# A change to a kernel

A Trainium2 kernel in raw Bass for eight cores. Each change is traced through the code before it is run; then its result is given, and at the end why.

## The inputs

The reference program's inputs, by name, type and shape, before any split over the cores:

~~~text
x: float32 [2, 2048, 512]
ctx_768: float32 [2, 77, 384]
L0_xattn_norm_g: float32 [512]
L0_xattn_norm_b: float32 [512]
L0_xattn_tnorm_g: float32 [384]
L0_xattn_tnorm_b: float32 [384]
L0_xattn_Wq: float32 [512, 512]
L0_xattn_bq: float32 [512]
L0_xattn_Wk: float32 [384, 512]
L0_xattn_bk: float32 [512]
L0_xattn_Wv: float32 [384, 512]
L0_xattn_bv: float32 [512]
L0_ffn_U1: float32 [512, 128]
L0_ffn_V1: float32 [128, 2048]
L0_ffn_b1: float32 [2048]
L0_ffn_U2: float32 [2048, 128]
L0_ffn_V2: float32 [128, 512]
L0_ffn_b2: float32 [512]
~~~

## The kernel

This version passes the check below.

~~~python
from contextlib import ExitStack
import numpy as np
import concourse.bass as bass
from concourse import mybir
ALU = mybir.AluOpType
ACT = mybir.ActivationFunctionType
AX = mybir.AxisListType
F32 = mybir.dt.float32
F32R = mybir.dt.float32r
P = 128
CORES = 8
EPS = 1e-5
HEADS = 16
DMA = 16
VECS = (("ng", 4), ("nb", 4), ("tg", 3), ("tb", 3), ("bq", 4), ("bk", 4), ("b1", 16))
def xattn_ffn(nc, x, ctx, vecs, rows, Wq, Wk, Wv, U1, V1, U2, V2, out):
    TB, D = x.shape
    N, L = ctx.shape
    F = V1.shape[1]
    RANK = V2.shape[0]
    HD = D // HEADS
    DC, LC, FC, TT = D // P, L // P, F // P, TB // P
    J = P // HD
    G = HEADS // J
    TH = TB // 2
    FP = FC // 2
    SCALE = float(HD) ** -0.5
    RING = 3
    HOLD = 3
    assert TB == 512 and D == 512 and RANK == P and J == 4 and DC == G
    with ExitStack() as stack:
        def sb(name, shape, dt=F32):
            return stack.enter_context(nc.sbuf_tensor(name, shape, dt))
        def sem(name):
            return stack.enter_context(nc.semaphore(name))
        xs = sb("xs", [P, TT, D])
        xn = sb("xn", [P, TT, D])
        x1 = sb("x1", [P, TT, D])
        xt = sb("xt", [P, DC, TB])
        wq = sb("wq", [P, G, DC * P])
        wk = sb("wk", [P, LC, D])
        wv = sb("wv", [P, LC, D])
        u1 = sb("u1", [P, DC, RANK])
        u1_chunks = sb("u1_chunks", [P, RANK])
        v1 = sb("v1", [P, F])
        u2 = sb("u2", [P, FC, RANK])
        v2 = sb("v2", [P, D])
        qh = sb("qh", [P, G, TB], F32R)
        ql = sb("ql", [P, G, TB], F32R)
        kf = sb("kf", [P, G, N])
        kbd = sb("kbd", [P, G, J * N], F32R)
        kh = sb("kh", [P, G, N], F32R)
        kl = sb("kl", [P, G, N], F32R)
        c_raw = sb("c_raw", [N, L])
        c_nrm = sb("c_nrm", [N, L])
        c_t = sb("c_t", [P, LC, N])
        vs = sb("vs", [N, D])
        ones = sb("ones", [N, G, HD])
        w = sb("w", [N, 2, HEADS, TH])
        yt = sb("yt", [P, 2, G, TH])
        mid = sb("mid", [P, 2, TB], F32R)
        mid2 = sb("mid2", [P, TB])
        hs = sb("hs", [P, HOLD, 2, 2 * TH], F32R)
        v1s = sb("v1s", [P, 2, F], F32R)
        u2s = sb("u2s", [P, 2, FC, RANK], F32R)
        row_v = sb("row_v", [N, D])
        row_o = sb("row_o", [P, D])
        vec = sb("vec", [P, sum(n for _, n in VECS)])
        ident = sb("ident", [P, P])
        select_raw = sb("select_raw", [P, G])
        mhalf = sb("mhalf", [P, 2])
        inv_d = sb("inv_d", [P, 1])
        bks = sb("bks", [P, G])
        table = sb("table", [P, 1])
        mneg = sb("mneg", [P, TT, P])
        mneg_t = sb("mneg_t", [P, TB], F32R)
        select = sb("select", [P, G, N], F32R)
        rinv = sb("rinv", [P, TT, HEADS])
        cst = sb("cst", [N, 6]); cmv = sb("cmv", [N, 2]); cvar = sb("cvar", [N, 1]); crs = sb("crs", [N, 1])
        st1 = sb("st1", [P, TT, 6]); mv1 = sb("mv1", [P, TT, 2]); var1 = sb("var1", [P, TT]); rs1 = sb("rs1", [P, TT])
        st2 = sb("st2", [P, TT, 6]); mv2 = sb("mv2", [P, TT, 2]); var2 = sb("var2", [P, TT]); rs2 = sb("rs2", [P, TT])
        y = xn
        x1b = xn
        x1t = xt
        sums = wk[:, 0, :].rearrange("p (a t) -> p a t", a=2)
        p_sb, mid_f = wk[:, 1, :], wk[:, 2, :]
        h = wv[:, 0:2, :]
        xo = xs
        col, at = {}, 0
        for name, n in VECS:
            col[name] = vec[:, at:at + n]
            at += n
        quad = stack.enter_context(nc.psum_tensor("quad", [P, J, 512], F32))
        high = [stack.enter_context(nc.psum_tensor(f"bank{i}", [P, 512], F32))[:] for i in range(J, 8)]
        bank = [quad[:, i, :] for i in range(J)] + high
        ctx_bank, key_bank, val_bank, mean_bank = bank[5], bank[4], bank[6], bank[5]
        turn_bank = [bank[0:2], bank[4:6]]
        q_bank = [[bank[6], bank[7], bank[6], bank[7]], [bank[7]] * G]
        max_bank = bank[0:4]
        turned_max = bank[0]
        y_bank = [[bank[4], bank[5]], [bank[0], bank[1]]]
        sum_bank = [bank[6], bank[2]]
        yb_bank = [[bank[4], bank[5]], [bank[3], bank[0]]]
        back_bank = [[bank[6], bank[4]], [bank[1], bank[0]]]
        p_bank = [bank[5], bank[1]]
        rsb_bank = [bank[6], bank[3]]
        h_bank = [bank[4], bank[7], bank[5]]
        u2_bank = [bank[6], bank[2]]
        out_bank = [bank[3], bank[0], bank[1], bank[6]]
        ctx_in = sem("ctx_in"); vec_in = sem("vec_in"); rowv_in = sem("rowv_in"); rowo_in = sem("rowo_in")
        x_in = [sem(f"x_in{t}") for t in range(TT)]
        wq_in = [sem(f"wq_in{g}") for g in range(G)]
        wk_in = [sem(f"wk_in{c}") for c in range(LC)]
        wv_in = sem("wv_in"); u1_in = sem("u1_in"); v1_in = sem("v1_in"); u2_in = sem("u2_in"); v2_in = sem("v2_in")
        out_done = sem("out_done")
        consts = sem("consts"); ident_done = sem("ident_done"); zeroed = sem("zeroed"); ones_done = sem("ones_done")
        select_sum = sem("select_sum"); select_done = sem("select_done")
        ctx_step = sem("ctx_step"); ctx_rstd = sem("ctx_rstd"); ctx_norm = sem("ctx_norm")
        ct_full = sem("ct_full"); ct_done = sem("ct_done")
        st1_done = sem("st1_done"); mv1_done = sem("mv1_done"); ln1_var = sem("ln1_var"); ln1_rstd = sem("ln1_rstd")
        norm_done = sem("norm_done"); xt_full = sem("xt_full"); xt_act = sem("xt_act"); xt_dve = sem("xt_dve")
        k_full = sem("k_full"); bks_done = sem("bks_done"); kf_done = sem("kf_done")
        kh_done = sem("kh_done"); kbd_dve = sem("kbd_dve"); kbd_act = sem("kbd_act"); kl_done = sem("kl_done")
        v_full = sem("v_full"); v_done = sem("v_done")
        u1_sum = sem("u1_sum"); mean_full = sem("mean_full"); u1_done = sem("u1_done")
        q_full = sem("q_full"); q_hi = sem("q_hi"); q_lo = sem("q_lo")
        max_full = sem("max_full"); max_done = sem("max_done"); mt_full = sem("mt_full"); mt_done = sem("mt_done")
        sc_full = sem("sc_full"); exp_done = sem("exp_done")
        y_full = sem("y_full"); sum_full = sem("sum_full"); yt_done = sem("yt_done"); sums_done = sem("sums_done")
        sb_full = sem("sb_full"); yb_full = sem("yb_full"); rinv_done = sem("rinv_done"); div_done = sem("div_done")
        x1_done = sem("x1_done"); st2_done = sem("st2_done"); mv2_done = sem("mv2_done")
        ln2_var = sem("ln2_var"); ln2_rstd = sem("ln2_rstd"); rsb_full = sem("rsb_full")
        back_full = sem("back_full"); x1t_done = sem("x1t_done")
        p_full = sem("p_full"); p_copy = sem("p_copy"); mid_f_done = sem("mid_f_done"); mid_hi = sem("mid_hi")
        mid_done = sem("mid_done")
        v1_hi = sem("v1_hi"); v1_lo = sem("v1_lo"); u2_hi = sem("u2_hi"); u2_lo = sem("u2_lo")
        h_full = sem("h_full"); gelu_done = sem("gelu_done"); h_hi_act = sem("h_hi_act"); h_hi_dve = sem("h_hi_dve")
        h_lo = sem("h_lo"); h_used = sem("h_used")
        mid2_done = sem("mid2_done"); x1b_done = sem("x1b_done"); out_full = sem("out_full"); out_sum = sem("out_sum")
        def half_cols(half):
            return slice(TH * half, TH * (half + 1))
        def tile_cols(t):
            return slice(P * t, P * (t + 1))
        block = stack.enter_context(nc.Block())
        @block.sync
        def _(sp):
            sp.dma_start(c_raw[:], ctx).then_inc(ctx_in, DMA)
            for t in range(2):
                sp.dma_start(xs[:, t, :], x[P * t:P * (t + 1), :]).then_inc(x_in[t], DMA)
            sp.dma_start(vec[:], vecs).then_inc(vec_in, DMA)
            for c in range(LC):
                sp.dma_start(wk[:, c, :], Wk[:, c, :]).then_inc(wk_in[c], DMA)
            for g in range(G):
                sp.dma_start(wq[:, g, :], Wq[g]).then_inc(wq_in[g], DMA)
            for t in range(2, TT):
                sp.dma_start(xs[:, t, :], x[P * t:P * (t + 1), :]).then_inc(x_in[t], DMA)
            sp.dma_start(wv[:], Wv).then_inc(wv_in, DMA)
            sp.dma_start(row_v[:], rows[:, 0:D].to_broadcast([N, D])).then_inc(rowv_in, DMA)
            sp.dma_start(u1[:], U1).then_inc(u1_in, DMA)
            sp.dma_start(v1[:], V1).then_inc(v1_in, DMA)
            sp.dma_start(u2[:], U2).then_inc(u2_in, DMA)
            sp.dma_start(v2[:], V2).then_inc(v2_in, DMA)
            sp.dma_start(row_o[:], rows[:, D:2 * D].to_broadcast([P, D])).then_inc(rowo_in, DMA)
            for t in range(TT):
                sp.wait_ge(out_sum, t + 1)
                sp.dma_start(out[P * t:P * (t + 1), :], xo[:, t, :]).then_inc(out_done, DMA)
            sp.wait_ge(out_done, DMA * TT)
        @block.tensor
        def _(pe):
            def warm_up(n):
                for _ in range(n):
                    pe.matmul(key_bank[:, 0:P], ident[:], ident[:], start=True, stop=True)
            def turn(t):
                half, i = divmod(t, 2)
                pe.wait_ge(norm_done, t + 1)
                if t == 2:
                    pe.wait_ge(ct_done, LC)
                    pe.wait_ge(kf_done, 1)
                for c in range(DC):
                    o = turn_bank[half][c // 2]
                    at = TH * (c % 2) + P * i
                    mm = pe.transpose(o[:, at:at + P], xn[:, t, P * c:P * (c + 1)], ident[:])
                    if i == 1 and c % 2 == 1:
                        mm.then_inc(xt_full, 1)
            def keys(c):
                pe.wait_ge(wk_in[c], DMA)
                pe.wait_ge(ct_done, c + 1)
                for g in range(G):
                    mm = pe.matmul(key_bank[:, N * g:N * (g + 1)], wk[:, c, P * g:P * (g + 1)], c_t[:, c, :],
                                   start=(c == 0 and g == 0), stop=(c == LC - 1 and g == G - 1))
                if c == LC - 1:
                    mm.then_inc(k_full, 1)
            def values(c):
                if c == 0:
                    pe.wait_ge(wv_in, DMA)
                    pe.wait_ge(q_lo, G - 1)
                mm = pe.matmul(val_bank[0:N, :], c_t[:, c, :], wv[:, c, :], start=(c == 0), stop=(c == LC - 1))
                if c == LC - 1:
                    mm.then_inc(v_full, 1)
            def mean_u1():
                pe.wait_ge(u1_sum, 1)
                pe.wait_ge(xt_dve, 4)
                pe.matmul(mean_bank[:, 0:RANK], inv_d[:].to_broadcast([P, P]), u1_chunks[:], start=True,
                          stop=True).then_inc(mean_full, 1)
            def project_q(half, g):
                o = q_bank[half][g]
                n = G * half + g
                if half == 0:
                    pe.wait_ge(wq_in[g], DMA)
                if half == 0 and g >= 2:
                    pe.wait_ge(q_lo, n - 1)
                if half == 1:
                    pe.wait_ge(q_lo, n)
                for i, c in enumerate((0, 2, 1, 3)):
                    if g == 0:
                        pe.wait_ge(xt_dve if c >= 2 else xt_act, 2 * half + i // 2 + 1)
                    mm = pe.matmul(o[:, 0:TH], wq[:, g, P * c:P * (c + 1)], xt[:, c, half_cols(half)],
                                   start=(i == 0), stop=(i == DC - 1))
                mm.then_inc(q_full, 1)
            def max_pass(half, g):
                n = G * half + g
                pe.wait_ge(q_hi, n + 1)
                if n == 0:
                    pe.wait_ge(kbd_dve, 2)
                    pe.wait_ge(kbd_act, 2)
                if half == 1 and g == 0:
                    pe.wait_ge(exp_done, G)
                for k in range(2):
                    t, s = 2 * half + k, 2 * g + k
                    if s >= 4:
                        pe.wait_ge(max_done, 2 * G * half + s - 3)
                    pe.matmul(max_bank[s % 4][:, 0:J * N], qh[:, g, tile_cols(t)], kbd[:, g, :],
                              start=True, stop=True).then_inc(max_full, 1)
            def turn_max(half):
                pe.wait_ge(max_done, 2 * G * (half + 1))
                for k in range(2):
                    mm = pe.transpose(turned_max[:, P * k:P * (k + 1)], mneg[:, 2 * half + k, :], ident[:])
                mm.then_inc(mt_full, 1)
            def scores(half, pair):
                if half or pair:
                    pe.wait_ge(exp_done, G * half + 2 * pair)
                if pair == 0:
                    pe.wait_ge(mt_done, half + 1)
                    pe.wait_ge(q_lo, G * half + G)
                if half == 0 and pair == 0:
                    pe.wait_ge(select_done, 1)
                    pe.wait_ge(kl_done, 1)
                tokens = half_cols(half)
                for i in range(2):
                    g = 2 * pair + i
                    at = slice(TH * i, TH * (i + 1))
                    for j in range(J):
                        r = slice(HD * j, HD * (j + 1))
                        pe.matmul(quad[0:N, j, at], kbd[r, g, N * j:N * (j + 1)], qh[r, g, tokens], start=True, stop=False)
                    for j in range(J):
                        r = slice(HD * j, HD * (j + 1))
                        pe.matmul(quad[0:N, j, at], kl[r, g, :], qh[r, g, tokens], start=False, stop=False)
                    for j in range(J):
                        r = slice(HD * j, HD * (j + 1))
                        pe.matmul(quad[0:N, j, at], kbd[r, g, N * j:N * (j + 1)], ql[r, g, tokens], start=False, stop=False)
                    for j in range(J):
                        r = slice(HD * j, HD * (j + 1))
                        mm = pe.matmul(quad[0:N, j, at], select[r, g, :], mneg_t[r, tokens], start=False, stop=True)
                mm.then_inc(sc_full, 1)
            def weights_values(half, g):
                pe.wait_ge(exp_done, G * half + (g + 1 if half == 0 else G))
                if half == 0 and g == 0:
                    pe.wait_ge(v_done, 1)
                    pe.wait_ge(ones_done, G)
                    pe.wait_ge(u1_done, 1)
                at = slice(TH * (g % 2), TH * (g % 2 + 1))
                for j in range(J):
                    hd = J * g + j
                    mm = pe.matmul(y_bank[half][g // 2][HD * j:HD * (j + 1), at], vs[:, HD * hd:HD * (hd + 1)],
                                   w[:, half, hd, :], start=True, stop=True)
                if g % 2:
                    mm.then_inc(y_full, 1)
                for j in range(J):
                    hd = J * g + j
                    mm = pe.matmul(sum_bank[half][HD * j:HD * (j + 1), 0:TH], ones[:, g, :], w[:, half, hd, :],
                                   start=(g == 0), stop=(g == G - 1))
                if g == G - 1:
                    mm.then_inc(sum_full, 1)
            def turn_y(half):
                pe.wait_ge(sums_done, half + 1)
                for k in range(2):
                    mm = pe.transpose(sum_bank[half][:, P * k:P * (k + 1)], sums[:, half, P * k:P * (k + 1)], ident[:])
                mm.then_inc(sb_full, 1)
                pe.wait_ge(yt_done, 2 * half + 2)
                for k in range(2):
                    for g in range(G):
                        mm = pe.transpose(yb_bank[half][k][:, P * g:P * (g + 1)], yt[:, half, g, P * k:P * (k + 1)],
                                          ident[:])
                    mm.then_inc(yb_full, 1)
            def turn_back(t):
                half, k = divmod(t, 2)
                pe.wait_ge(x1_done, t + 1)
                if t == 0:
                    pe.wait_ge(rinv_done, 2)
                for c in range(DC):
                    mm = pe.transpose(back_bank[half][k][:, P * c:P * (c + 1)], x1[:, t, P * c:P * (c + 1)], ident[:])
                mm.then_inc(back_full, 1)
            def down1(half):
                pe.wait_ge(x1t_done, 2 * half + 2)
                if half == 0:
                    pe.wait_ge(u1_done, 1)
                for c in range(DC):
                    mm = pe.matmul(p_bank[half][:, 0:TH], u1[:, c, :], x1t[:, c, half_cols(half)],
                                   start=(c == 0), stop=(c == DC - 1))
                mm.then_inc(p_full, 1)
            def spread_rstd(half):
                pe.wait_ge(ln2_rstd, half + 1)
                for k in range(2):
                    t = 2 * half + k
                    mm = pe.matmul(rsb_bank[half][:, P * k:P * (k + 1)], rs2[:, t:t + 1].to_broadcast([P, P]), ident[:],
                                   start=True, stop=True)
                mm.then_inc(rsb_full, 1)
            def hidden(half, pair):
                n = FP * half + pair
                if pair == 0:
                    pe.wait_ge(mid_hi, half + 1)
                if n == 0:
                    pe.wait_ge(v1_lo, 4)
                if n == 1:
                    pe.wait_ge(q_lo, 2 * G)
                if n == 2:
                    pe.wait_ge(mid_done, 1)
                if n >= RING:
                    pe.wait_ge(gelu_done, 2 * (n + 1 - RING))
                for i in range(2):
                    cols = slice(P * (2 * pair + i), P * (2 * pair + i + 1))
                    o = h_bank[n % RING][:, TH * i:TH * (i + 1)]
                    pe.matmul(o, v1s[:, 0, cols], mid[:, 0, half_cols(half)], start=True, stop=False)
                    pe.matmul(o, v1s[:, 1, cols], mid[:, 0, half_cols(half)], start=False, stop=False)
                    if pair == 0:
                        pe.wait_ge(mid_done, half + 1)
                    mm = pe.matmul(o, v1s[:, 0, cols], mid[:, 1, half_cols(half)], start=False, stop=True)
                mm.then_inc(h_full, 1)
            def down2(half, pair):
                n = FP * half + pair
                if half == 0:
                    pe.wait_ge(h_hi_act, pair + 1)
                else:
                    pe.wait_ge(h_hi_dve, pair + 1)
                if n == 0:
                    pe.wait_ge(u2_lo, 4)
                o = u2_bank[half][:, 0:TH]
                for i in range(2):
                    f = 2 * pair + i
                    for part in range(2):
                        pe.matmul(o, u2s[:, part, f, :], hs[:, n % HOLD, 0, TH * i:TH * (i + 1)],
                                  start=(f == 0 and part == 0), stop=False)
                pe.wait_ge(h_lo, n + 1)
                for i in range(2):
                    f = 2 * pair + i
                    mm = pe.matmul(o, u2s[:, 0, f, :], hs[:, n % HOLD, 1, TH * i:TH * (i + 1)],
                                   start=False, stop=(f == FC - 1))
                mm.then_inc(h_used, 1)
            def up2(t):
                pe.wait_ge(mid2_done, t + 1)
                if t == 0:
                    pe.wait_ge(v2_in, DMA)
                    pe.wait_ge(mid_done, 2)
                if t == 3:
                    pe.wait_ge(mid2_done, 2)
                pe.matmul(out_bank[t][:], mid2[:, tile_cols(t)], v2[:], start=True, stop=True).then_inc(out_full, 1)
            pe.wait_ge(ident_done, 1)
            warm_up(9)
            pe.wait_ge(ctx_norm, 1)
            for c in range(LC):
                mm = pe.transpose(ctx_bank[:, N * c:N * (c + 1)], c_nrm[:, P * c:P * (c + 1)], ident[0:N, 0:N])
            mm.then_inc(ct_full, 1)
            warm_up(2)
            turn(0)
            keys(0)
            turn(1)
            keys(1)
            keys(2)
            project_q(0, 0)
            project_q(0, 1)
            max_pass(0, 0)
            project_q(0, 2)
            max_pass(0, 1)
            project_q(0, 3)
            max_pass(0, 2)
            turn(2)
            turn(3)
            max_pass(0, 3)
            values(0)
            values(1)
            turn_max(0)
            values(2)
            scores(0, 0)
            project_q(1, 0)
            scores(0, 1)
            mean_u1()
            project_q(1, 1)
            for g in range(G):
                weights_values(0, g)
            project_q(1, 2)
            max_pass(1, 0)
            turn_y(0)
            max_pass(1, 1)
            project_q(1, 3)
            turn_back(0)
            max_pass(1, 2)
            turn_back(1)
            max_pass(1, 3)
            down1(0)
            spread_rstd(0)
            turn_max(1)
            scores(1, 0)
            hidden(0, 0)
            scores(1, 1)
            hidden(0, 1)
            hidden(0, 2)
            for g in range(G):
                weights_values(1, g)
            down2(0, 0)
            hidden(0, 3)
            turn_y(1)
            for pair in range(1, FP):
                down2(0, pair)
                if pair + RING < FP:
                    hidden(0, pair + RING)
                if pair == 3:
                    turn_back(2)
                if pair == 4:
                    turn_back(3)
                if pair == 5:
                    down1(1)
                    spread_rstd(1)
            for pair in range(RING):
                hidden(1, pair)
            for pair in range(FP):
                down2(1, pair)
                if pair == 1:
                    up2(0)
                    up2(1)
                if pair + RING < FP:
                    hidden(1, pair + RING)
            up2(2)
            up2(3)
        @block.scalar
        def _(act):
            def turned(half):
                act.wait_ge(xt_full, 2 * half + 1)
                for c in range(2):
                    act.activation(xt[:, c, half_cols(half)], turn_bank[half][0][:, TH * c:TH * (c + 1)], ACT.Identity,
                                   bias=col["nb"][:, c:c + 1], scale=col["ng"][:, c:c + 1]).then_inc(xt_act, 1)
            def query(half, g):
                act.wait_ge(q_full, G * half + g + 1)
                act.activation(qh[:, g, half_cols(half)], q_bank[half][g][:, 0:TH], ACT.Identity,
                               bias=col["bq"][:, g:g + 1]).then_inc(q_hi, 1)
            def exponent(half, g):
                act.wait_ge(sc_full, 2 * half + g // 2 + 1)
                act.activation(w[:, half, J * g:J * (g + 1), :], quad[0:N, :, TH * (g % 2):TH * (g % 2 + 1)],
                               ACT.Exp).then_inc(exp_done, 1)
            def lift(half, i):
                act.wait_ge(y_full, 2 * half + i + 1)
                act.activation(yt[:, half, 2 * i:2 * i + 2, :], y_bank[half][i][:].rearrange("p (g t) -> p g t", g=2),
                               ACT.Copy).then_inc(yt_done, 1)
            def turned_back(t):
                half, k = divmod(t, 2)
                act.wait_ge(back_full, t + 1)
                act.activation(x1t[:, :, tile_cols(t)], back_bank[half][k][:].rearrange("p (c t) -> p c t", c=DC),
                               ACT.Copy).then_inc(x1t_done, 1)
            def copy_p(half):
                act.wait_ge(p_full, half + 1)
                act.activation(p_sb[:, half_cols(half)], p_bank[half][:, 0:TH], ACT.Copy).then_inc(p_copy, 1)
            def weight_hi(part):
                cols = slice(D * part, D * (part + 1))
                act.wait_ge(v1_in, DMA)
                act.activation(v1s[:, 0, cols], v1[:, cols], ACT.Copy).then_inc(v1_hi, 1)
            def weight2_hi(part):
                four = slice(4 * part, 4 * (part + 1))
                act.wait_ge(u2_in, DMA)
                act.activation(u2s[:, 0, four, :], u2[:, four, :], ACT.Copy).then_inc(u2_hi, 1)
            def gelu(half, pair):
                n = FP * half + pair
                act.wait_ge(h_full, n + 1)
                if n >= 2:
                    act.wait_ge(h_lo, n - 1)
                for i in range(2):
                    f = 2 * pair + i
                    act.activation(h[:, n % 2, TH * i:TH * (i + 1)], h_bank[n % RING][:, TH * i:TH * (i + 1)],
                                   ACT.Gelu_apprx_tanh, bias=col["b1"][:, f:f + 1]).then_inc(gelu_done, 1)
            def round_h(pair):
                act.wait_ge(gelu_done, 2 * pair + 2)
                if pair >= HOLD:
                    act.wait_ge(h_used, pair + 1 - HOLD)
                act.activation(hs[:, pair % HOLD, 0, :], h[:, pair % 2, :], ACT.Copy).then_inc(h_hi_act, 1)
            act.wait_ge(consts, 1)
            act.activation(table[:], mhalf[:, 0:1], ACT.Exp)
            act.wait_ge(vec_in, DMA)
            act.wait_ge(ct_full, 1)
            for c in range(LC):
                act.activation(c_t[:, c, :], ctx_bank[:, N * c:N * (c + 1)], ACT.Identity, bias=col["tb"][:, c:c + 1],
                               scale=col["tg"][:, c:c + 1]).then_inc(ct_done, 1)
            turned(0)
            act.wait_ge(kh_done, 1)
            act.wait_ge(zeroed, 1)
            for j in range(2, J):
                act.activation(kbd[HD * j:HD * (j + 1), :, N * j:N * (j + 1)], kh[HD * j:HD * (j + 1), :, :],
                               ACT.Copy).then_inc(kbd_act, 1)
            for g in range(G):
                query(0, g)
            turned(1)
            weight_hi(0)
            weight_hi(1)
            exponent(0, 0)
            exponent(0, 1)
            query(1, 0)
            weight_hi(2)
            exponent(0, 2)
            exponent(0, 3)
            weight_hi(3)
            query(1, 1)
            lift(0, 0)
            lift(0, 1)
            weight2_hi(0)
            weight2_hi(1)
            query(1, 2)
            weight2_hi(2)
            weight2_hi(3)
            query(1, 3)
            turned_back(0)
            turned_back(1)
            copy_p(0)
            for g in range(G):
                exponent(1, g)
            act.activation(table[:], mhalf[:, 0:1], ACT.Gelu_apprx_tanh)
            gelu(0, 0)
            round_h(0)
            lift(1, 0)
            gelu(0, 1)
            lift(1, 1)
            round_h(1)
            for pair in range(2, FP):
                gelu(0, pair)
                round_h(pair)
                if pair == 4:
                    turned_back(2)
                if pair == 5:
                    turned_back(3)
                if pair == 6:
                    copy_p(1)
            for pair in range(FP):
                gelu(1, pair)
        @block.vector
        def _(dve):
            def stats1(t):
                dve.wait_ge(x_in[t], DMA)
                dve.bn_stats(st1[:, t, :], xs[:, t, :]).then_inc(st1_done, 1)
            def variance1(half):
                two = slice(2 * half, 2 * half + 2)
                for t in (2 * half, 2 * half + 1):
                    dve.wait_ge(st1_done, t + 1)
                    dve.bn_aggr(mv1[:, t, :], st1[:, t, :]).then_inc(mv1_done, 1)
                dve.wait_ge(mv1_done, 2 * half + 2)
                dve.tensor_scalar(var1[:, two], mv1[:, two, 1], 1.0 + EPS, EPS * EPS, ALU.mult, ALU.add).then_inc(ln1_var, 1)
            def normalise(half):
                dve.wait_ge(ln1_rstd, half + 1)
                for t in (2 * half, 2 * half + 1):
                    dve.tensor_scalar(xn[:, t, :], xs[:, t, :], mv1[:, t, 0:1], rs1[:, t:t + 1], ALU.subtract,
                                      ALU.mult).then_inc(norm_done, 1)
            def turned(half):
                dve.wait_ge(xt_full, 2 * half + 2)
                for c in range(2, DC):
                    dve.tensor_scalar(xt[:, c, half_cols(half)], turn_bank[half][1][:, TH * (c - 2):TH * (c - 1)],
                                      col["ng"][:, c:c + 1], col["nb"][:, c:c + 1], ALU.mult, ALU.add).then_inc(xt_dve, 1)
            def query_lo(half, g):
                n = G * half + g
                dve.wait_ge(q_hi, n + 1)
                dve.scalar_tensor_tensor(out=ql[:, g, half_cols(half)], in0=q_bank[half][g][:, 0:TH],
                                         scalar=col["bq"][:, g:g + 1], in1=qh[:, g, half_cols(half)], op0=ALU.add,
                                         op1=ALU.subtract).then_inc(q_lo, 1)
            def reduce_max(half, g):
                for k in range(2):
                    t, s = 2 * half + k, 2 * g + k
                    dve.wait_ge(max_full, 2 * G * half + s + 1)
                    dve.tensor_reduce(mneg[:, t, g:g + HD * (J - 1) + 1:HD],
                                      max_bank[s % 4][:, 0:J * N].rearrange("p (j n) -> p j n", j=J), AX.X, ALU.max,
                                      negate=True).then_inc(max_done, 1)
            def turned_max_copy(half):
                dve.wait_ge(mt_full, half + 1)
                dve.tensor_copy(mneg_t[:, half_cols(half)], turned_max[:, 0:TH]).then_inc(mt_done, 1)
            def sums_copy(half):
                dve.wait_ge(sum_full, half + 1)
                dve.tensor_copy(sums[:, half, :], sum_bank[half][:, 0:TH]).then_inc(sums_done, 1)
            def invert(half):
                dve.wait_ge(sb_full, half + 1)
                for k in range(2):
                    dve.reciprocal(rinv[:, 2 * half + k, :].rearrange("p (g j) -> p g j", j=J),
                                   sum_bank[half][:, P * k:P * (k + 1)].rearrange("p (j i) -> p i j", j=J)[:, 0:G, :]).then_inc(rinv_done, 1)
            def divide(t):
                half, k = divmod(t, 2)
                dve.wait_ge(rinv_done, t + 1)
                dve.wait_ge(yb_full, t + 1)
                dve.tensor_tensor(y[:, t, :].rearrange("p (h d) -> p h d", d=HD),
                                  yb_bank[half][k][:].rearrange("p (h d) -> p h d", d=HD),
                                  rinv[:, t, :].unsqueeze(2).to_broadcast([P, HEADS, HD]), ALU.mult).then_inc(div_done, 1)
            def residual(t):
                dve.wait_ge(div_done, t + 1)
                dve.tensor_tensor(x1[:, t, :], xs[:, t, :], y[:, t, :], ALU.add).then_inc(x1_done, 1)
            def stats2(t):
                dve.wait_ge(x1_done, t + 1)
                dve.bn_stats(st2[:, t, :], x1[:, t, :]).then_inc(st2_done, 1)
            def variance2(half):
                two = slice(2 * half, 2 * half + 2)
                for t in (2 * half, 2 * half + 1):
                    dve.wait_ge(st2_done, t + 1)
                    dve.bn_aggr(mv2[:, t, :], st2[:, t, :]).then_inc(mv2_done, 1)
                dve.wait_ge(mv2_done, 2 * half + 2)
                dve.tensor_scalar(var2[:, two], mv2[:, two, 1], EPS, None, ALU.add).then_inc(ln2_var, 1)
            def middle(half):
                cols = half_cols(half)
                dve.wait_ge(p_copy, half + 1)
                dve.wait_ge(rsb_full, half + 1)
                dve.tensor_tensor(mid_f[:, cols], rsb_bank[half][:, 0:TH], p_sb[:, cols], ALU.mult).then_inc(mid_f_done, 1)
                dve.wait_ge(mid_f_done, half + 1)
                dve.tensor_copy(mid[:, 0, cols], mid_f[:, cols]).then_inc(mid_hi, 1)
                dve.wait_ge(mid_hi, half + 1)
                dve.tensor_tensor(mid[:, 1, cols], mid_f[:, cols], mid[:, 0, cols], ALU.subtract).then_inc(mid_done, 1)
            def split(half, pair):
                n = FP * half + pair
                if half == 0:
                    dve.wait_ge(h_hi_act, pair + 1)
                else:
                    dve.wait_ge(gelu_done, 2 * n + 2)
                    dve.wait_ge(h_used, n + 1 - HOLD)
                    dve.tensor_copy(hs[:, n % HOLD, 0, :], h[:, n % 2, :]).then_inc(h_hi_dve, 1)
                    dve.wait_ge(h_hi_dve, pair + 1)
                dve.tensor_tensor(hs[:, n % HOLD, 1, :], h[:, n % 2, :], hs[:, n % HOLD, 0, :],
                                  ALU.subtract).then_inc(h_lo, 1)
            def middle2(t):
                half = t // 2
                dve.wait_ge(h_used, FP * (half + 1))
                at = P * (t % 2)
                dve.tensor_copy(mid2[:, tile_cols(t)], u2_bank[half][:, at:at + P]).then_inc(mid2_done, 1)
            def result(t):
                dve.wait_ge(x1b_done, t + 1)
                dve.wait_ge(out_full, t + 1)
                dve.tensor_tensor(xo[:, t, :], out_bank[t][:], x1b[:, t, :], ALU.add).then_inc(out_sum, 1)
            dve.wait_ge(ident_done, 1)
            dve.tensor_reduce(select_raw[:], ident[:].rearrange("p (j i) -> p i j", j=J)[:, 0:G, :], AX.X,
                              ALU.add).then_inc(select_sum, 1)
            dve.wait_ge(ctx_in, DMA)
            dve.bn_stats(cst[:], c_raw[:]).then_inc(ctx_step, 1)
            stats1(0)
            dve.wait_ge(ctx_step, 1)
            dve.bn_aggr(cmv[:], cst[:]).then_inc(ctx_step, 1)
            dve.wait_ge(ctx_step, 2)
            dve.tensor_scalar(cvar[:], cmv[:, 1:2], EPS, None, ALU.add).then_inc(ctx_step, 1)
            stats1(1)
            variance1(0)
            dve.wait_ge(ctx_rstd, 1)
            dve.tensor_scalar(c_nrm[:], c_raw[:], cmv[:, 0:1], crs[:], ALU.subtract, ALU.mult).then_inc(ctx_norm, 1)
            normalise(0)
            dve.wait_ge(vec_in, DMA)
            dve.tensor_scalar(bks[:], col["bk"], SCALE, None, ALU.mult).then_inc(bks_done, 1)
            turned(0)
            dve.wait_ge(k_full, 1)
            dve.wait_ge(bks_done, 1)
            dve.scalar_tensor_tensor(out=kf[:], in0=key_bank[:, 0:G * N].rearrange("p (g n) -> p g n", g=G), scalar=SCALE,
                                     in1=bks[:].unsqueeze(2).to_broadcast([P, G, N]), op0=ALU.mult,
                                     op1=ALU.add).then_inc(kf_done, 1)
            dve.wait_ge(kf_done, 1)
            dve.tensor_copy(kh[:], kf[:]).then_inc(kh_done, 1)
            dve.wait_ge(kh_done, 1)
            dve.wait_ge(zeroed, 1)
            for j in range(2):
                dve.tensor_copy(kbd[HD * j:HD * (j + 1), :, N * j:N * (j + 1)],
                                kh[HD * j:HD * (j + 1), :, :]).then_inc(kbd_dve, 1)
            query_lo(0, 0)
            stats1(2)
            stats1(3)
            variance1(1)
            dve.wait_ge(zeroed, 2)
            reduce_max(0, 0)
            query_lo(0, 1)
            normalise(1)
            reduce_max(0, 1)
            query_lo(0, 2)
            reduce_max(0, 2)
            query_lo(0, 3)
            reduce_max(0, 3)
            turned_max_copy(0)
            turned(1)
            dve.wait_ge(u1_in, DMA)
            dve.tensor_reduce(u1_chunks[:], u1[:].rearrange("p c n -> p n c"), AX.X, ALU.add).then_inc(u1_sum, 1)
            dve.wait_ge(v_full, 1)
            dve.wait_ge(rowv_in, DMA)
            dve.tensor_tensor(vs[:], val_bank[0:N, :], row_v[:], ALU.add).then_inc(v_done, 1)
            dve.wait_ge(mean_full, 1)
            dve.tensor_tensor(u1[:], u1[:], mean_bank[:, 0:RANK].unsqueeze(1).to_broadcast([P, DC, RANK]),
                              ALU.subtract).then_inc(u1_done, 1)
            query_lo(1, 0)
            query_lo(1, 1)
            sums_copy(0)
            query_lo(1, 2)
            invert(0)
            divide(0)
            residual(0)
            divide(1)
            residual(1)
            reduce_max(1, 0)
            reduce_max(1, 1)
            stats2(0)
            stats2(1)
            variance2(0)
            query_lo(1, 3)
            reduce_max(1, 2)
            reduce_max(1, 3)
            turned_max_copy(1)
            middle(0)
            sums_copy(1)
            split(0, 0)
            invert(1)
            divide(2)
            residual(2)
            split(0, 1)
            divide(3)
            residual(3)
            split(0, 2)
            stats2(2)
            stats2(3)
            variance2(1)
            for pair in range(3, 6):
                split(0, pair)
            middle(1)
            split(0, 6)
            split(0, 7)
            split(1, 0)
            middle2(0)
            middle2(1)
            split(1, 1)
            split(1, 2)
            result(0)
            split(1, 3)
            result(1)
            for pair in range(4, FP):
                split(1, pair)
            middle2(2)
            middle2(3)
            result(2)
            result(3)
        @block.gpsimd
        def _(pool):
            pool.memset(mhalf[:], -0.5).then_inc(consts, 1)
            pool.memset(ident[:], 0.0).then_inc(consts, 1)
            pool.memset(inv_d[:], 1.0 / D)
            pool.wait_ge(consts, 2)
            pool.affine_select(out=ident[:], in_=ident[:], compare_op=ALU.not_equal, fill=1.0, base=0,
                               pattern=[[-1, P]], channel_multiplier=1).then_inc(ident_done, 1)
            pool.memset(kbd[:].bitcast(F32), 0.0).then_inc(zeroed, 1)
            pool.memset(mneg[:], 0.0).then_inc(zeroed, 1)
            pool.wait_ge(ctx_step, 3)
            pool.tensor_tensor(crs[:], cvar[:], mhalf[0:N, 0:1], ALU.pow).then_inc(ctx_rstd, 1)
            pool.wait_ge(ln1_var, 1)
            pool.tensor_tensor(rs1[:, 0:2], var1[:, 0:2], mhalf[:], ALU.pow).then_inc(ln1_rstd, 1)
            pool.memset(ones[:], 0.0).then_inc(zeroed, 1)
            pool.wait_ge(zeroed, 3)
            for g in range(G):
                pool.memset(ones[:, g, g:g + 1], 1.0).then_inc(ones_done, 1)
            pool.wait_ge(select_sum, 1)
            pool.tensor_copy(select[:], select_raw[:].unsqueeze(2).to_broadcast([P, G, N])).then_inc(select_done, 1)
            pool.wait_ge(kh_done, 1)
            pool.tensor_tensor(kl[:], kf[:], kh[:], ALU.subtract).then_inc(kl_done, 1)
            pool.wait_ge(ln1_var, 2)
            pool.tensor_tensor(rs1[:, 2:4], var1[:, 2:4], mhalf[:], ALU.pow).then_inc(ln1_rstd, 1)
            for part in range(4):
                cols = slice(D * part, D * (part + 1))
                pool.wait_ge(v1_hi, part + 1)
                pool.tensor_tensor(v1s[:, 1, cols], v1[:, cols], v1s[:, 0, cols], ALU.subtract).then_inc(v1_lo, 1)
            for part in range(4):
                four = slice(4 * part, 4 * (part + 1))
                pool.wait_ge(u2_hi, part + 1)
                pool.tensor_tensor(u2s[:, 1, four, :], u2[:, four, :], u2s[:, 0, four, :], ALU.subtract).then_inc(u2_lo, 1)
            pool.wait_ge(ln2_var, 1)
            pool.tensor_tensor(rs2[:, 0:2], var2[:, 0:2], mhalf[:], ALU.pow).then_inc(ln2_rstd, 1)
            pool.wait_ge(rowo_in, DMA)
            for half in range(2):
                if half:
                    pool.wait_ge(ln2_var, 2)
                    pool.tensor_tensor(rs2[:, 2:4], var2[:, 2:4], mhalf[:], ALU.pow).then_inc(ln2_rstd, 1)
                for t in (2 * half, 2 * half + 1):
                    pool.wait_ge(x1_done, t + 1)
                    pool.tensor_tensor(x1b[:, t, :], x1[:, t, :], row_o[:], ALU.add).then_inc(x1b_done, 1)
def build():
    nc = bass.Bass("TRN2", target_bir_lowering=False, num_devices=CORES)
    shapes = [("x", (512, 512)), ("ctx", (77, 384)), ("vecs", (P, sum(n for _, n in VECS))), ("rows", (1, 1024)),
              ("Wq", (4, P, 512)), ("Wk", (P, 3, 512)), ("Wv", (P, 3, 512)), ("U1", (P, 4, 128)), ("V1", (P, 2048)),
              ("U2", (P, 16, 128)), ("V2", (P, 512))]
    args = [nc.dram_tensor(f"in_{n}", s, F32, kind="ExternalInput").ap() for n, s in shapes]
    args.append(nc.dram_tensor("out", (512, 512), F32, kind="ExternalOutput").ap())
    xattn_ffn(nc, *args)
    return nc
def kernel(**inputs):
    from concourse.bass_utils import run_bass_kernel_spmd
    a = {n: np.asarray(v) for n, v in inputs.items()}
    att, ffn = "L0_xattn_", "L0_ffn_"
    x, ctx = a["x"], a["ctx_768"]
    B, T, D = x.shape
    per_batch = CORES // B
    TB = T // per_batch
    def chunked(w):
        return w.reshape(-1, P, w.shape[1]).transpose(1, 0, 2)
    vec_of = {"ng": att + "norm_g", "nb": att + "norm_b", "tg": att + "tnorm_g", "tb": att + "tnorm_b",
              "bq": att + "bq", "bk": att + "bk", "b1": ffn + "b1"}
    wq = chunked(a[att + "Wq"]).reshape(P, -1, D // P, P).transpose(2, 0, 1, 3).reshape(D // P, P, D)
    shared = {
        "vecs": np.concatenate([a[vec_of[n]].reshape(-1, P).T for n, _ in VECS], axis=1),
        "rows": np.concatenate([a[att + "bv"], a[ffn + "b2"]]).reshape(1, -1),
        "Wq": wq, "Wk": chunked(a[att + "Wk"]), "Wv": chunked(a[att + "Wv"]), "U1": chunked(a[ffn + "U1"]),
        "V1": a[ffn + "V1"], "U2": chunked(a[ffn + "U2"]), "V2": a[ffn + "V2"],
    }
    shared = {f"in_{n}": np.ascontiguousarray(v) for n, v in shared.items()}
    maps = []
    for c in range(CORES):
        b, i = divmod(c, per_batch)
        maps.append({"in_x": np.ascontiguousarray(x[b, TB * i:TB * (i + 1)]), "in_ctx": np.ascontiguousarray(ctx[b]), **shared})
    r = run_bass_kernel_spmd(build(), maps, core_ids=list(range(CORES)))
    return np.stack([r.results[c]["out"] for c in range(CORES)]).reshape(B, T, D)
~~~

## The check

Each version is built for the chip and then run in the instruction-level simulator with its race detector on. The run must end, and the outputs must be finite and agree with the reference within bounds. A version can fail by a data race, a semaphore race, a deadlock, NaN or inf, wrong values, a read of memory that it has not written, or a refusal by the build. The simulator fills memory that was never written with NaN and refuses most reads of bytes that still belong to an earlier tile.

## Change 1, to the kernel above

~~~diff
--- before.py
+++ after.py
@@ -95,7 +95,7 @@
         bank = [quad[:, i, :] for i in range(J)] + high
         ctx_bank, key_bank, val_bank, mean_bank = bank[5], bank[4], bank[6], bank[5]
         turn_bank = [bank[0:2], bank[4:6]]
-        q_bank = [[bank[6], bank[7], bank[6], bank[7]], [bank[7]] * G]
+        q_bank = [[bank[6], bank[7], bank[6], bank[7]], [bank[7], bank[6], bank[6], bank[7]]]
         max_bank = bank[0:4]
         turned_max = bank[0]
         y_bank = [[bank[4], bank[5]], [bank[0], bank[1]]]
@@ -210,7 +210,9 @@
                 if half == 0 and g >= 2:
                     pe.wait_ge(q_lo, n - 1)
                 if half == 1:
-                    pe.wait_ge(q_lo, n)
+                    pe.wait_ge(q_lo, G + (0, 0, 2, 1)[g])
+                if half == 1 and g == 1:
+                    pe.wait_ge(v_done, 1)
                 for i, c in enumerate((0, 2, 1, 3)):
                     if g == 0:
                         pe.wait_ge(xt_dve if c >= 2 else xt_act, 2 * half + i // 2 + 1)
@@ -268,6 +270,7 @@
                     pe.wait_ge(v_done, 1)
                     pe.wait_ge(ones_done, G)
                     pe.wait_ge(u1_done, 1)
+                    pe.wait_ge(q_lo, 2 * G - 1)
                 at = slice(TH * (g % 2), TH * (g % 2 + 1))
                 for j in range(J):
                     hd = J * g + j
@@ -395,27 +398,29 @@
             scores(0, 1)
             mean_u1()
             project_q(1, 1)
-            for g in range(G):
-                weights_values(0, g)
             project_q(1, 2)
             max_pass(1, 0)
-            turn_y(0)
             max_pass(1, 1)
             project_q(1, 3)
+            max_pass(1, 2)
+            weights_values(0, 0)
+            max_pass(1, 3)
+            weights_values(0, 1)
+            weights_values(0, 2)
+            weights_values(0, 3)
+            turn_max(1)
+            scores(1, 0)
+            turn_y(0)
+            scores(1, 1)
             turn_back(0)
-            max_pass(1, 2)
             turn_back(1)
-            max_pass(1, 3)
             down1(0)
             spread_rstd(0)
-            turn_max(1)
-            scores(1, 0)
+            for g in range(G):
+                weights_values(1, g)
             hidden(0, 0)
-            scores(1, 1)
             hidden(0, 1)
             hidden(0, 2)
-            for g in range(G):
-                weights_values(1, g)
             down2(0, 0)
             hidden(0, 3)
             turn_y(1)
@@ -516,26 +521,27 @@
             exponent(0, 3)
             weight_hi(3)
             query(1, 1)
-            lift(0, 0)
-            lift(0, 1)
+            query(1, 2)
+            query(1, 3)
             weight2_hi(0)
             weight2_hi(1)
-            query(1, 2)
+            lift(0, 0)
             weight2_hi(2)
+            lift(0, 1)
             weight2_hi(3)
-            query(1, 3)
+            exponent(1, 0)
+            exponent(1, 1)
+            exponent(1, 2)
             turned_back(0)
+            exponent(1, 3)
             turned_back(1)
+            act.activation(table[:], mhalf[:, 0:1], ACT.Gelu_apprx_tanh)
             copy_p(0)
-            for g in range(G):
-                exponent(1, g)
-            act.activation(table[:], mhalf[:, 0:1], ACT.Gelu_apprx_tanh)
-            gelu(0, 0)
-            round_h(0)
             lift(1, 0)
-            gelu(0, 1)
             lift(1, 1)
-            round_h(1)
+            for pair in range(2):
+                gelu(0, pair)
+                round_h(pair)
             for pair in range(2, FP):
                 gelu(0, pair)
                 round_h(pair)
@@ -697,26 +703,26 @@
                               ALU.subtract).then_inc(u1_done, 1)
             query_lo(1, 0)
             query_lo(1, 1)
+            query_lo(1, 2)
+            reduce_max(1, 0)
+            reduce_max(1, 1)
+            query_lo(1, 3)
+            reduce_max(1, 2)
+            reduce_max(1, 3)
             sums_copy(0)
-            query_lo(1, 2)
+            turned_max_copy(1)
             invert(0)
             divide(0)
             residual(0)
             divide(1)
             residual(1)
-            reduce_max(1, 0)
-            reduce_max(1, 1)
             stats2(0)
             stats2(1)
             variance2(0)
-            query_lo(1, 3)
-            reduce_max(1, 2)
-            reduce_max(1, 3)
-            turned_max_copy(1)
+            sums_copy(1)
             middle(0)
-            sums_copy(1)
+            invert(1)
             split(0, 0)
-            invert(1)
             divide(2)
             residual(2)
             split(0, 1)
~~~

### Trace

1. The diff, hunk by hunk.
 - `q_bank[1]` goes from bank 7 four times to banks 7, 6, 6, 7.
 - `project_q` for half 1 now waits `q_lo` at 4, 4, 6, 5 for g = 0..3. For g = 1 it also waits `v_done` 1.
 - `weights_values(0, 0)` gains a wait for `q_lo` 7.
 - The tensor queue moves `max_pass(1, *)`, `turn_max(1)` and `scores(1, *)` earlier. It places `weights_values(0, *)`, `turn_y(0)` and `turn_back` among them, and puts `weights_values(1, *)` before `hidden(0, 0)`.
 - The scalar queue moves `query(1, 2)`, `query(1, 3)`, the lifts, the exponents, the Gelu table touch and `copy_p(0)`. Both `lift(1, *)` now precede `gelu(0, 0)`.
 - The vector queue moves `query_lo(1, *)` and `reduce_max(1, *)` before `sums_copy(0)`, and `turned_max_copy(1)` before `invert(0)`. Its later order is `sums_copy(1)`, `middle(0)`, `invert(1)`, `split(0, 0)`, `divide(2)`.

2. Query banks: is every old reader finished before each new write?
 - `project_q(1, 0)` writes bank 7 after `q_lo` 4, so all half-0 queries have been read.
 - `project_q(1, 1)` writes bank 6, last used as `val_bank`. `dve.tensor_tensor(vs[:], val_bank...)` increments `v_done`, and that wait is present. The half-0 g = 2 reader of bank 6 is covered by `q_lo` 4.
 - `project_q(1, 2)` reuses bank 6 after `q_lo` 6, which `query_lo(1, 1)` gives. That call itself waited for `q_hi` 6, so both readers are done.
 - `project_q(1, 3)` reuses bank 7 after `q_lo` 5, given by `query_lo(1, 0)`.
 All four close.

3. Do those waits make progress? The scalar queue runs `query(1, 0)`, `weight_hi(2)`, `exponent(0, 2)`, `exponent(0, 3)`, `weight_hi(3)`, then `query(1, 1..3)`. `scores(0, 1)` precedes `project_q(1, 1)` on the tensor queue and needs `exp_done` 2, already given. The vector queue runs `query_lo(1, 0)`, `(1, 1)` and `(1, 2)` in succession. `project_q(1, 2)` needs only the first two, so it proceeds.

4. Maximum passes of half 1, banks 0 to 3. The first one waits `exp_done` 4, so the half-0 scores have been read. s = 4, 5 wait `max_done` 9 and 10, from `reduce_max(1, 0)`. s = 6, 7 wait 11 and 12, from `reduce_max(1, 1)`. On the vector queue both come before `query_lo(1, 3)`, which needs `q_hi` 8 from `project_q(1, 3)`. That projection is issued before `max_pass(1, 2)`. No cycle arises here.

5. `weights_values(0, 0)` now sits between `max_pass(1, 2)` and `max_pass(1, 3)`. Does the sum group in bank 6 survive? `sum_bank[0]` is bank 6, whose last reader is `query_lo(1, 2)`, giving `q_lo` 7. The new wait covers it. `max_pass(1, 3)` writes banks 2 and 3, so no clear of written-bits touches bank 6 between g = 0 and g = 1; the Trainium skill's PSUM page limits the clear to the bank written. `y_bank[0]` is banks 4 and 5. Their turned-x readers were waited for in `project_q(1, 0)` through `xt_act` 4 and `xt_dve` 4, and the mean reader by `u1_done`.

6. `turn_max(1)` waits `max_done` 16, and `reduce_max(1, 3)` provides it before `sums_copy(0)`. It writes bank 0, free by then. `scores(1, 0)` waits `mt_done` 2 and `q_lo` 8. The vector queue passes `sums_copy(0)` because `weights_values(0, 3)` precedes `turn_max(1)`; then `turned_max_copy(1)` gives `mt_done` 2. `turn_y(0)` needs `sums_done` 1 and `yt_done` 2; both lifts stand before `exponent(1, 0)`. `scores(1, 1)` needs `exp_done` 6, given by `exponent(1, 1)`. This part progresses.

7. `turn_back(0)` writes bank 6 after `rinv_done` 2, and `turn_back(1)` writes bank 4 after `x1_done` 2, past `divide(0)`. `down1(0)` writes bank 5, past `divide(1)`. `spread_rstd(0)` writes bank 6 after `x1t_done` 2 was waited. `exponent(1, 2)` waits only `sc_full` 4 ahead of `turned_back(0)`, and `scores(1, 1)` is issued before `turn_back(0)`. `ln2_rstd` 1 comes from `variance2(0)` and the gpsimd power, after `weight2_hi(3)`. These all close.

8. `weights_values(1, *)` waits `exp_done` 8, so banks 0, 1 and 2 are free, and `exponent(1, 3)` does not depend on it. `sum_full` reaches 2, so `sums_copy(1)` passes. `middle(0)` needs `p_copy` 1 and `rsb_full` 1, both available, and yields `mid_hi` and `mid_done`.

9. The next vector instruction is `invert(1)`. Can its wait be met? It runs `dve.wait_ge(sb_full, half + 1)`, that is `sb_full` 2. The only increment is `mm.then_inc(sb_full, 1)` in `turn_y`; `turn_y(0)` gives 1 and `turn_y(1)` gives 2.
 The tensor order after `weights_values(1, 3)` is `hidden(0, 0)`, `hidden(0, 1)`, `hidden(0, 2)`, `down2(0, 0)`, `hidden(0, 3)`, `turn_y(1)`. The three hidden calls pass: `mid_done` 1, `v1_lo` 4 and `q_lo` 8 hold. For n = 2, `n >= RING` is false.
 `down2(0, 0)` has n = 0. It passes `h_hi_act` 1, since `gelu(0, 0)` and `round_h(0)` need no `h_lo`, and it passes `u2_lo` 4. It then reaches `pe.wait_ge(h_lo, n + 1)`, that is `h_lo` 1.
 The only increment of `h_lo` is in `split`, and the first one is `split(0, 0)`, placed after `invert(1)` on the vector queue. Each queue issues its waits in program order, so vector stops at `sb_full` 2 and tensor stops at `h_lo` 1, each ahead of the instruction the other needs. The cycle closes on every schedule.

10. Could another queue break it? Scalar runs on through `gelu(0, 1)`, `round_h(1)`, then `gelu(0, 2)`, which waits `h_lo` 1 and also stops. `lift(1, *)` has given `yt_done` 4, yet that does not increment `sb_full`. Gpsimd gives `x1b_done` 1 and 2, then waits `ln2_var` 2 from `variance2(1)`, far behind `invert(1)`. Sync waits `out_sum`. None supplies `h_lo` or `sb_full`.

11. Is some fault met before the stop? `hidden(0, 0)` writes bank 4 after `x1t_done` 2. `hidden(0, 1)` writes bank 7 after `q_lo` 8, and `hidden(0, 2)` writes bank 5 after `mid_done` 1, which implies `p_copy` 1. `down2(0, 0)` writes bank 6 behind `mid_done` as well. `lift(1, *)` reads banks 0 and 1 behind `y_full`. Every new semaphore threshold sits on a counter raised by one engine only. No race is found on the reached path.

12. Weighing: the bank reassignment and its waits hold. The certain fault is the moved `invert(1)`: vector needs `turn_y(1)`, which sits behind `down2(0, 0)`, which needs `split(0, 0)`, which sits behind `invert(1)`. The forecast is a deadlock with no output tile stored.

Verdict before the run: it deadlocks (chance of passing: 2 in 100).

### Result

The version deadlocked.

~~~text
DeadlockException: Deadlock detected!
simulate(): machine quiescent with 5 timeline(s) still parked — deadlock:
  Core 0: DVE waits for PE, PE waits for DVE.
  Core 0: DVE is stuck at I-1086 (EventSemaphore, just before kernel.py:600): sb_full (Sem165) is 1 and must be >= 2. PE I-520 (Matmult, kernel.py:290) would add 1, but comes 12 instructions after I-508, where PE is stuck.
  Core 0: PE is stuck at I-508 (EventSemaphore, just before kernel.py:359): h_lo (Sem190) is 0 and must be >= 1. DVE I-1090 (TensorTensor, kernel.py:640) would add 1, but comes 4 instructions after I-1086, where DVE is stuck; 15 more instructions would add to it.
  Core 0: PL is stuck at I-1242 (EventSemaphore, just before kernel.py:792): ln2_var (Sem172) is 1 and must be >= 2. DVE I-1114 (TensorScalarPtr, kernel.py:621) would add 1, but comes 28 instructions after I-1086, where DVE is stuck.
  Core 0: SP is stuck at I-66 (EventSemaphore, just before kernel.py:166): out_sum (Sem195) is 0 and must be >= 1. DVE I-1153 (TensorTensor, kernel.py:650) would add 1, but comes 67 instructions after I-1086, where DVE is stuck; 3 more instructions would add to it.
  Core 0: ACT is stuck at I-859 (EventSemaphore, just before kernel.py:491): h_lo (Sem190) is 0 and must be >= 1. DVE I-1090 (TensorTensor, kernel.py:640) would add 1, but comes 4 instructions after I-1086, where DVE is stuck; 15 more instructions would add to it.
~~~

## Trying a fix

Step 9 found this: DVE holds at `sb_full` 1 of 2 in `invert(1)`, PE at `h_lo` 0 of 1 in `down2(0, 0)`. The moved `invert(1)` is the faulty line; the patch puts `split(0, 0)` before it again.

~~~diff
--- before.py
+++ after.py
@@ -722,6 +722,6 @@
             sums_copy(1)
             middle(0)
+            split(0, 0)
             invert(1)
-            split(0, 0)
             divide(2)
             residual(2)
~~~

`split(0, 0)` needs only `h_hi_act` 1, which `hidden(0, 0)`, `gelu(0, 0)` and `round_h(0)` give without `turn_y(1)`. It then raises `h_lo` to 1, so `down2(0, 0)` ends and `turn_y(1)` raises `sb_full` to 2 for `invert(1)`. From `divide(2)` on, the vector order is that of the passing kernel. The patch adds no write or count. The remaining risk is a bank hazard in the part never reached; the banks traced there have their readers waited for. Chance of passing: 93 in 100.

The patched version passed the check.

The run confirms that moving `split(0, 0)` ahead of `invert(1)` removes the deadlock and that the whole check then passes; it was not run on a chip. The patch cures the fault and adds no wait. It gives up the earlier place of `invert(1)` and keeps the rest of the change. By the code, moving `turn_y(1)` ahead of `down2(0, 0)` would also break the cycle; no run above tests it.

## Why change 1 failed

The deciding rule comes from the code and the message: each queue stops at its first unmet wait. The kernel before the change also had `down2(0, 0)` ahead of `turn_y(1)` on the tensor queue, but there `split(0, 0)` stood before `invert(1)`. A chip would hang too, since these are real waits and the Trainium skill's page on debugging hangs lists an unsatisfiable set of semaphore waits as a cause; not run there.

The trace in hindsight. Step 9 decided it, and step 10 placed the other three stops where the message has them. One detail of step 1 is false: it places `turn_back` among the moved maximum passes and scores, while in the diff both `turn_back` calls come after `scores(1, 1)`, as step 7 says of `turn_back(0)`. The verdict does not rest on that slip. The recounted thresholds hold: `q_lo` 4, 4, 6, 5, and `max_done` 9 to 12. The patched version keeps the new query banks and their waits, so its pass supports steps 2 to 8 within the simulator. No second fault showed.

To carry over. When a call that waits is moved earlier on one engine's queue, list the increments it now precedes, and check that the engine it waits for needs none of them, directly or through another queue, before its own matching increment.
